# Start-up of a hand-synchronised two-layer attention kernel: weight loading and splitting in finer pieces, opening of the score banks, and the order of the first mask and value copies

A Trainium2 kernel in raw Bass, reviewed for correctness before it was run.

## The reference

~~~python
import numpy as np
import jax
import jax.numpy as jnp
def _softmax(x, axis=-1):
    return jax.nn.softmax(x, axis=axis)
def _gelu(x):
    return jax.nn.gelu(x, approximate=True)
def _silu(x):
    return jax.nn.silu(x)
def _sigmoid(x):
    return jax.nn.sigmoid(x)
def _layernorm(x, axis=-1, eps=1e-05):
    m = jnp.mean(x, axis=axis, keepdims=True)
    v = jnp.var(x, axis=axis, keepdims=True)
    return (x - m) / jnp.sqrt(v + eps)
def _scatter_add(tgt, idx, src, axis=0):
    return tgt.at[idx].add(src)
def _segment_sum(src, seg, n):
    return jax.ops.segment_sum(src, seg, n)
kernel_name = 'mk_xattn_seq_d2_seqx_r2_c2e7a7'
def setup_inputs(seed: int=0):
    np.random.seed(seed)
    _w = jnp.asarray
    def _rec_inputs():
        import jax
        import jax.numpy as jnp
        _rk = jax.random.key(seed)
        x = -0.000125 + 0.9999 * jax.random.normal(jax.random.fold_in(_rk, 1), (16, 256, 2048), jnp.float32)
        _lenS = 256 - jax.random.randint(jax.random.fold_in(_rk, 7), (16,), 0, max(1, 256 // 4) + 1, jnp.int32)
        _lenS2 = 256 - jax.random.randint(jax.random.fold_in(_rk, 8), (16,), 0, max(1, 256 // 4) + 1, jnp.int32)
        _ctx_4096P = jax.random.normal(jax.random.fold_in(_rk, 11), (16, 16, 2048), jnp.float32)
        _ctx_4096c = jax.random.dirichlet(jax.random.fold_in(_rk, 511), 0.3 * jnp.ones((16,), jnp.float32), (16, 256))
        _ctx_4096t = jnp.einsum('bsk,bkd->bsd', _ctx_4096c, _ctx_4096P)
        _ctx_4096t = _ctx_4096t * jax.lax.rsqrt(jnp.mean(jnp.square(_ctx_4096t)) + 1e-12) * 0.953939
        ctx_4096 = -1.52775e-05 + 0.999936 * (_ctx_4096t + 0.3 * jax.random.normal(jax.random.fold_in(_rk, 611), (16, 256, 2048), jnp.float32))
        _validS = jnp.arange(256)[None, :] < _lenS[:, None]
        _validS2 = jnp.arange(256)[None, :] < _lenS2[:, None]
        _causal = jnp.tril(jnp.ones((256, 256), dtype=bool))
        mask_Bx1x4096_ff1 = jnp.where(jnp.ones((16, 1, 2048), dtype=bool), 1.0, 0.0).astype(jnp.float32)
        return (x, ctx_4096, mask_Bx1x4096_ff1)
    x, ctx_4096, mask_Bx1x4096_ff1 = _rec_inputs()
    def _L0_xattn_setup():
        import jax, jax.numpy as jnp
        import numpy as np
        NUM_HEADS = 8
        EPS = 1e-05
        def _conv1x1(W, b, t):
            return jnp.einsum('oc,bcl->bol', W, t) + b[None, :, None]
        key = jax.random.key(seed)
        ks = jax.random.split(key, 12)
        B, C, E, L = (16, 256, 256, 2048)
        s = lambda k, shape, sc=1.0: jax.random.normal(k, shape, dtype=jnp.float32) * sc
        return {'x': s(ks[0], (B, E, L)), 'y': s(ks[1], (B, C, L)), 'Wq': s(ks[2], (E, C), 0.02), 'bq': jnp.zeros((E,), jnp.float32), 'Wk': s(ks[3], (E, C), 0.02), 'bk': jnp.zeros((E,), jnp.float32), 'Wv': s(ks[4], (E, E), 0.02), 'bv': jnp.zeros((E,), jnp.float32), 'Wo': s(ks[5], (E, E), 0.02), 'bo': jnp.zeros((E,), jnp.float32), 'gn_w': jnp.ones((E,), jnp.float32), 'gn_b': jnp.zeros((E,), jnp.float32)}
    _L0_xattn_all = _L0_xattn_setup()
    _L0_xattn_in = {k: v for k, v in _L0_xattn_all.items() if k in ('Wq', 'bq', 'Wk', 'bk', 'Wv', 'bv', 'Wo', 'bo', 'gn_w', 'gn_b')}
    del _L0_xattn_all
    def _L1_xattn_setup():
        import jax, jax.numpy as jnp
        import numpy as np
        NUM_HEADS = 8
        CHUNK = 64
        EPS = 1e-05
        NEG = -1000000000.0
        def _chunk_attn(q, k, v, masks, W_in, b_in, W_out, b_out):
            N, C, T = q.shape
            H, Dh = (NUM_HEADS, C // NUM_HEADS)
            nc = T // CHUNK
            Wq, Wk, Wv = jnp.split(W_in, 3, axis=0)
            bq, bk, bv = jnp.split(b_in, 3, axis=0)
            def proj(t, W, b):
                t = t.transpose(0, 2, 1) @ W.T + b
                return t.reshape(N, nc, CHUNK, H, Dh)
            qh = proj(q, Wq, bq)
            kh = proj(k, Wk, bk)
            vh = proj(v, Wv, bv)
            scale = 1.0 / jnp.sqrt(jnp.asarray(Dh, q.dtype))
            scores = jnp.einsum('bnqhd,bnkhd->bnhqk', qh, kh) * scale
            km = masks[:, 0, :].reshape(N, nc, CHUNK)
            scores = scores + jnp.where(km[:, :, None, None, :] > 0, 0.0, NEG)
            attn = jax.nn.softmax(scores, axis=-1)
            out = jnp.einsum('bnhqk,bnkhd->bnqhd', attn, vh).reshape(N, T, C)
            out = out @ W_out.T + b_out
            out = out.transpose(0, 2, 1) * masks
            return out
        key = jax.random.key(seed)
        ks = jax.random.split(key, 8)
        N, C, T = (4, 256, 2048)
        x = jax.random.normal(ks[0], (N, C, T), dtype=jnp.float32)
        q = jax.random.normal(ks[1], (N, C, T), dtype=jnp.float32)
        k = jax.random.normal(ks[2], (N, C, T), dtype=jnp.float32)
        v = jax.random.normal(ks[3], (N, C, T), dtype=jnp.float32)
        masks = jnp.ones((N, 1, T), dtype=jnp.float32)
        s = 1.0 / np.sqrt(C)
        W_in = jax.random.normal(ks[4], (3 * C, C), dtype=jnp.float32) * s
        b_in = jnp.zeros((3 * C,), dtype=jnp.float32)
        W_out = jax.random.normal(ks[5], (C, C), dtype=jnp.float32) * s
        b_out = jnp.zeros((C,), dtype=jnp.float32)
        return {'x': x, 'q': q, 'k': k, 'v': v, 'masks': masks, 'W_in': W_in, 'b_in': b_in, 'W_out': W_out, 'b_out': b_out}
    _L1_xattn_all = _L1_xattn_setup()
    _L1_xattn_in = {k: v for k, v in _L1_xattn_all.items() if k in ('W_in', 'b_in', 'W_out', 'b_out')}
    del _L1_xattn_all
    return {'x': x, 'ctx_4096': ctx_4096, 'mask_Bx1x4096_ff1': mask_Bx1x4096_ff1, 'L0_xattn_Wq': _L0_xattn_in['Wq'], 'L0_xattn_bq': _L0_xattn_in['bq'], 'L0_xattn_Wk': _L0_xattn_in['Wk'], 'L0_xattn_bk': _L0_xattn_in['bk'], 'L0_xattn_Wv': _L0_xattn_in['Wv'], 'L0_xattn_bv': _L0_xattn_in['bv'], 'L0_xattn_Wo': _L0_xattn_in['Wo'], 'L0_xattn_bo': _L0_xattn_in['bo'], 'L0_xattn_gn_w': _L0_xattn_in['gn_w'], 'L0_xattn_gn_b': _L0_xattn_in['gn_b'], 'L1_xattn_W_in': _L1_xattn_in['W_in'], 'L1_xattn_b_in': _L1_xattn_in['b_in'], 'L1_xattn_W_out': _L1_xattn_in['W_out'], 'L1_xattn_b_out': _L1_xattn_in['b_out']}
def reference(x, ctx_4096, mask_Bx1x4096_ff1, L0_xattn_Wq, L0_xattn_bq, L0_xattn_Wk, L0_xattn_bk, L0_xattn_Wv, L0_xattn_bv, L0_xattn_Wo, L0_xattn_bo, L0_xattn_gn_w, L0_xattn_gn_b, L1_xattn_W_in, L1_xattn_b_in, L1_xattn_W_out, L1_xattn_b_out):
    import jax
    import jax.numpy as jnp
    def _L0_xattn_ref(x, y, Wq, bq, Wk, bk, Wv, bv, Wo, bo, gn_w, gn_b):
        import jax, jax.numpy as jnp
        import numpy as np
        NUM_HEADS = 8
        EPS = 1e-05
        def _conv1x1(W, b, t):
            return jnp.einsum('oc,bcl->bol', W, t) + b[None, :, None]
        B, E, Lx = x.shape
        H = NUM_HEADS
        Dh = E // H
        q = _conv1x1(Wq, bq, y).reshape(B, H, Dh, -1)
        k = _conv1x1(Wk, bk, y).reshape(B, H, Dh, -1)
        v = _conv1x1(Wv, bv, x).reshape(B, H, Dh, Lx)
        scores = jnp.einsum('bhdl,bhel->bhde', q, k) / jnp.sqrt(jnp.float32(E))
        attn = jax.nn.softmax(scores, axis=-1)
        out = jnp.einsum('bhde,bhel->bhdl', attn, v).reshape(B, E, Lx)
        o = _conv1x1(Wo, bo, out) + x
        mu = jnp.mean(o, axis=(1, 2), keepdims=True)
        var = jnp.var(o, axis=(1, 2), keepdims=True)
        o_hat = (o - mu) * jax.lax.rsqrt(var + EPS)
        return o_hat * gn_w[None, :, None] + gn_b[None, :, None]
    def _L1_xattn_ref(x, q, k, v, masks, W_in, b_in, W_out, b_out):
        import jax, jax.numpy as jnp
        import numpy as np
        NUM_HEADS = 8
        CHUNK = 64
        EPS = 1e-05
        NEG = -1000000000.0
        def _chunk_attn(q, k, v, masks, W_in, b_in, W_out, b_out):
            N, C, T = q.shape
            H, Dh = (NUM_HEADS, C // NUM_HEADS)
            nc = T // CHUNK
            Wq, Wk, Wv = jnp.split(W_in, 3, axis=0)
            bq, bk, bv = jnp.split(b_in, 3, axis=0)
            def proj(t, W, b):
                t = t.transpose(0, 2, 1) @ W.T + b
                return t.reshape(N, nc, CHUNK, H, Dh)
            qh = proj(q, Wq, bq)
            kh = proj(k, Wk, bk)
            vh = proj(v, Wv, bv)
            scale = 1.0 / jnp.sqrt(jnp.asarray(Dh, q.dtype))
            scores = jnp.einsum('bnqhd,bnkhd->bnhqk', qh, kh) * scale
            km = masks[:, 0, :].reshape(N, nc, CHUNK)
            scores = scores + jnp.where(km[:, :, None, None, :] > 0, 0.0, NEG)
            attn = jax.nn.softmax(scores, axis=-1)
            out = jnp.einsum('bnhqk,bnkhd->bnqhd', attn, vh).reshape(N, T, C)
            out = out @ W_out.T + b_out
            out = out.transpose(0, 2, 1) * masks
            return out
        out = _chunk_attn(q, k, v, masks, W_in, b_in, W_out, b_out) + x
        mu = jnp.mean(out, axis=2, keepdims=True)
        var = jnp.mean(jnp.square(out - mu), axis=2, keepdims=True)
        return (out - mu) * jax.lax.rsqrt(var + EPS)
    x = _L0_xattn_ref(x, ctx_4096, L0_xattn_Wq, L0_xattn_bq, L0_xattn_Wk, L0_xattn_bk, L0_xattn_Wv, L0_xattn_bv, L0_xattn_Wo, L0_xattn_bo, L0_xattn_gn_w, L0_xattn_gn_b)
    x = _L1_xattn_ref(x, ctx_4096, ctx_4096, ctx_4096, mask_Bx1x4096_ff1, L1_xattn_W_in, L1_xattn_b_in, L1_xattn_W_out, L1_xattn_b_out)
    return x
_drawn_inputs = setup_inputs
def setup_inputs(seed=0):
    import zlib
    import numpy as np
    out = dict(_drawn_inputs(seed))
    spreads = {'L0_xattn_bq': (0.0, 0.1),
     'L0_xattn_bk': (0.0, 0.1),
     'L0_xattn_bv': (0.0, 0.8),
     'L0_xattn_bo': (0.0, 0.8),
     'L0_xattn_gn_w': (1.0, 0.2),
     'L0_xattn_gn_b': (0.0, 0.8),
     'L1_xattn_b_in': (0.0, 0.443),
     'L1_xattn_b_out': (0.0, 0.8)}
    factors = {}
    for name, (base, spread) in spreads.items():
        noise = np.random.default_rng([zlib.crc32(name.encode()), seed]).standard_normal(out[name].shape)
        drawn = base * np.exp(spread * noise) if base else spread * noise
        out[name] = jnp.asarray(drawn.astype(out[name].dtype))
    for name, factor in factors.items():
        out[name] = (out[name] * factor).astype(out[name].dtype)
    return out
~~~

## The kernel before

This version passed the check below.

Parts that the change does not touch are left out, as marked.

~~~python
import concourse.bass as bass
from concourse import mybir
from contextlib import ExitStack
F32 = mybir.dt.float32
F32R = mybir.dt.float32r
BF16 = mybir.dt.bfloat16
ALU = mybir.AluOpType
ACT = mybir.ActivationFunctionType
AX = mybir.AxisListType
P = 128
SAMPLES, E, L = 16, 256, 2048
HEADS, CHUNK, DH = 8, 64, 32
HALVES = E // P
BT = 512
BLOCKS = L // BT
PAIRS = BT // P
SLOTS = BLOCKS * PAIRS
HP = HEADS // 2
QUADS = BLOCKS // 2
EPS = 1e-5
UPPER = ((0, 0), (0, 1), (1, 1))
W_HALF = 2 * HALVES * E
NEG = -1e9
SCALE0 = 1.0 / E ** 0.5
SCALE1 = 1.0 / DH ** 0.5
OFF_HEAD = -3e38
Q_W, K_W, V_W, O_W = range(4)
C_IDENT, C_HEAD, C_RESID, C_MEAN, C_NEG = 0, P, 2 * P, 2 * P + 2 * E, 3 * P + 2 * E
C_ALL = C_NEG + P
V_BQ0, V_BV0, V_BO0, V_GW, V_GB, V_BQ1, V_BK1, V_BV1, V_BO1 = range(9)
S_GRAM = (1, 2, 4, 5)
S_HL, S_HLT, S_SUM, S_T1, S_SC, S_U, S_M, S_X, S_MX = 5, 6, 7, 8, 9, 10, 11, 11, 12
S_TAIL = 12
BEHIND_VALUES = (1, 3)
IN_SAMPLE = {(3, 0): 1}
IN_FIRST = {(0, 0): 4, (0, 1): 4, (1, 0): 4, (1, 1): 4, (2, 0): 4, (2, 1): 4}
X1_ORDER = ((0, 0), (2, 0), (3, 0), (0, 1), (1, 1), (2, 1), (3, 1))
T_Z, T_STORE = 3, (10, 12, 13, 14)
def build(nc, x, ctx, ctx_t, mask, w0, w1, cols, bk0, consts, out):
# ... lines 40 to 44 left out
    with es:
        def sb(name, shape, dt=F32):
            return es.enter_context(nc.sbuf_tensor(name, shape, dt))
        def sem(name):
            return es.enter_context(nc.semaphore(name))
# ... lines 50 to 74 left out
        blocked = sb("blocked", [P, 2, QUADS, P])
        prob = sb("prob", [P, 2, HP, QUADS, HALVES, P])
        prob_t = sb("prob_t", [P, HP, QUADS, HALVES, 2, CHUNK])
        row_max = sb("row_max", [P, 2, 2, 2 * HEADS])
        row_sum = sb("row_sum", [P, 2, 2, 2 * HEADS])
        row_inv = sb("row_inv", [P, 2, 2, 2 * HEADS])
        y_sums = sb("y_sums", [P, HALVES, BLOCKS])
        y_sum = sb("y_sum", [P, HALVES])
        y_sum_b = sb("y_sum_b", [P, HALVES, DH])
        work_a = sb("work_a", [P, HALVES, E])
        work_b = sb("work_b", [P, HALVES, E])
        hl = t1 = m_t = work_a
        gram = u0 = work_b
        v_row = sb("v_row", [P, HALVES, DH])
        a0 = sb("a0", [P, HALVES, DH])
        a0_wide = sb("a0_wide", [P, HALVES, P])
        a0_max = sb("a0_max", [P, HALVES])
        a0_sum = sb("a0_sum", [P, HALVES])
        m_hi = sb("m_hi", [P, HALVES, E], F32R)
        m_lo = sb("m_lo", [P, HALVES, E], F32R)
        o_bias = sb("o_bias", [P, HALVES])
        o_sb = sb("o_sb", [P, HALVES, L])
        u_sb = sb("u_sb", [P, HALVES, L])
        o_stats = sb("o_stats", [P, HALVES * BLOCKS, 6])
        o_mv = sb("o_mv", [P, 2])
        o_mu = sb("o_mu", [P, 1])
        o_dev = sb("o_dev", [P, 2])
        o_var = sb("o_var", [P, 1])
        o_rstd = sb("o_rstd", [P, 1])
        carrier = sb("carrier", [P, 4])
        power = sb("power", [P, HALVES])
        gn = sb("gn", [P, 2, HALVES])
        z_stats = sb("z_stats", [P, HALVES, BLOCKS, 6])
        z_mv = sb("z_mv", [P, HALVES, 2])
        z_var = sb("z_var", [P, HALVES])
        z_rstd = sb("z_rstd", [P, HALVES])
        z_neg_mean = sb("z_neg_mean", [P, HALVES])
        z_neg_shift = sb("z_neg_shift", [P, HALVES])
        s_ps = es.enter_context(nc.psum_tensor("s_ps", [P, HP, QUADS, HALVES, 2, CHUNK], F32))
        pt_ps = s_ps[:, :, :, :, :, :].rearrange("p i f g c k -> p i f g (c k)")
        av_ps = s_ps[:, 0:2].rearrange("p c f g e k -> p c (f g e k)").rearrange("p c (g j q) -> p c g j q", g=HALVES, j=PAIRS)
        pj_ps = [es.enter_context(nc.psum_tensor(f"pj_ps{i}", [P, 512], F32)) for i in range(2)]
        l0_ps = [es.enter_context(nc.psum_tensor(f"l0_ps{i}", [P, 512], F32)) for i in range(2)]
        wqk_in, wvo_in, cols_in, consts_in, w0_in = sem("wqk_in"), sem("wvo_in"), sem("cols_in"), sem("consts_in"), sem("w0_in")
        zeros_set, banks_open, mask_set = sem("zeros_set"), sem("banks_open"), sem("mask_set")
        consts_done = sem("consts_done")
        w_hi_done = sem("w_hi_done")
        w_lo_done = sem("w_lo_done")
        c1_ready, head_ones = sem("c1_ready"), sem("head_ones")
        y_in = [sem(f"y_in{i}") for i in range(2)]
        yt_in = [sem(f"yt_in{i}") for i in range(2)]
        x_in = [sem(f"x_in{i}") for i in range(2)]
        mask_b_in = [sem(f"mask_b_in{i}") for i in range(BLOCKS)]
        y_hi_done, y_lo_done = sem("y_hi_done"), sem("y_lo_done")
        yt_hi_done, yt_lo_done = sem("yt_hi_done"), sem("yt_lo_done")
        x_hi_done, x_lo_done = sem("x_hi_done"), sem("x_lo_done")
        blocked_done = sem("blocked_done")
        scores_ready, max_done, shifted = sem("scores_ready"), sem("max_done"), sem("shifted")
        exp_done, sum_done, inv_done = sem("exp_done"), sem("sum_done"), sem("inv_done")
        probs_done, transposed, pt_copied = sem("probs_done"), sem("transposed"), sem("pt_copied")
        av_ready, att_hi_done, att_lo_done = sem("av_ready"), sem("att_hi_done"), sem("att_lo_done")
        qkv_ready, qkv_copied = sem("qkv_ready"), sem("qkv_copied")
        wout_ready, u_done = sem("wout_ready"), sem("u_done")
        upper_done, lower_ready = sem("upper_done"), sem("lower_ready")
        gram_ready, hl_copied, gram_half = sem("gram_ready"), sem("hl_copied"), sem("gram_half")
        hlt_ready, gram_done = sem("hlt_ready"), sem("gram_done")
        y_sum_step, y_sum_done = sem("y_sum_step"), sem("y_sum_done")
        t1_ready, t1_done = sem("t1_ready"), sem("t1_done")
        sc0_ready, a0_step, a0_shift, a0_exp, a0_done = sem("sc0_ready"), sem("a0_step"), sem("a0_shift"), sem("a0_exp"), sem("a0_done")
        u0_ready, u0_copied = sem("u0_ready"), sem("u0_copied")
        m_ready, m_done, m_hi_done, m_lo_done, o_bias_done = sem("m_ready"), sem("m_done"), sem("m_hi_done"), sem("m_lo_done"), sem("o_bias_done")
        mx_ready, o_copied, o_stats_done = sem("mx_ready"), sem("o_copied"), sem("o_stats_done")
        o_aggr, mean_ready, dev_step, dev_done, var_ready = sem("o_aggr"), sem("mean_ready"), sem("dev_step"), sem("dev_done"), sem("var_ready")
        gn_step, gn_step2, gn_done, x1_done = sem("gn_step"), sem("gn_step2"), sem("gn_done"), sem("x1_done")
        power_set = sem("power_set")
        c1_done = sem("c1_done")
        z_done, z_stats_done, z_step, z_norm_step, z_rstd_done, z_norm_done = (
            sem("z_done"), sem("z_stats_done"), sem("z_step"), sem("z_norm_step"), sem("z_rstd_done"), sem("z_norm_done"))
        z_tail, final_done = sem("z_tail"), sem("final_done")
        z_pool, x1_tail, x1_own, z_neg_step, final_act, result_act = sem("z_pool"), sem("x1_tail"), sem("x1_own"), sem("z_neg_step"), sem("final_act"), sem("result_act")
        stored = [sem(f"stored{i}") for i in range(BLOCKS)]
        def count(n, per, i, inc=1):
            return n * (per * inc) + (i + 1) * inc
# ... lines 158 to 167 left out
            return x_hi, x_lo
        def over_samples(eng, body):
            for n in range(SAMPLES):
                body(n, n == 0, n == SAMPLES - 1)
        block = es.enter_context(nc.Block())
        @block.sync
        def _(sp):
            def load_y(n, b):
                if exists(n, 4, b - 2):
                    sp.wait_ge(y_hi_done, count(n, 4, b - 2))
                if exists(n, 4, b - 2):
                    sp.wait_ge(y_lo_done, count(n, 4, b - 2))
                sp.dma_start(y_raw[:, b % 2], y_d[n + b // 4][:, :, (b % 4) * BT:(b % 4 + 1) * BT]).then_inc(y_in[b % 2], 16)
            def load_yt(n, q):
                if exists(n, 4, q - 2):
                    sp.wait_ge(yt_hi_done, count(n, 4, q - 2))
                if exists(n, 4, q - 2):
                    sp.wait_ge(yt_lo_done, count(n, 4, q - 2))
                sp.dma_start(yt_raw[:, q % 2], yt_d[n + q // 4][:, (q % 4) * PAIRS:(q % 4 + 1) * PAIRS, :]).then_inc(yt_in[q % 2], 16)
            def load_x(n, q):
                if exists(n, 4, q - 2):
                    sp.wait_ge(x_hi_done, count(n, 4, q - 2))
                if exists(n, 4, q - 2):
                    sp.wait_ge(x_lo_done, count(n, 4, q - 2))
                sp.dma_start(x_raw[:, q % 2], x_d[n + q // 4][:, :, (q % 4) * BT:(q % 4 + 1) * BT]).then_inc(x_in[q % 2], 16)
            def load_mask_b(n, b):
                if exists(n, 8, 2 * (b - 4) + 1):
                    sp.wait_ge(u_done, count(n, 8, 2 * (b - 4) + 1))
                sp.dma_start(mask_b[:, b % 4], mask[n + b // 4][:, (b % 4) * BT:(b % 4 + 1) * BT].to_broadcast([P, BT])).then_inc(mask_b_in[b % 4], 16)
            def store(n, q):
                if n == SAMPLES - 2 and q >= 2:
                    sp.wait_ge(final_act, q - 1)
                elif q == 1:
                    sp.wait_ge(result_act, n + 1)
                else:
                    sp.wait_ge(final_done, count(n, 3, (0, 1, 1, 2)[q]))
                sp.dma_start(out_d[n][:, :, q * BT:(q + 1) * BT], o_sb[:, :, q * BT:(q + 1) * BT]).then_inc(stored[q], 16)
            w_raw = u_sb[:, :, :].rearrange("p h t -> p (h t)")
            load_y(0, 0)
            sp.dma_start(w_raw[:, 0:W_HALF], w1[:, 0:W_HALF]).then_inc(wqk_in, 16)
            sp.dma_start(col[:, :, :], cols).then_inc(cols_in, 16)
            sp.dma_start(w_raw[:, W_HALF:2 * W_HALF], w1[:, W_HALF:2 * W_HALF]).then_inc(wvo_in, 16)
            load_mask_b(0, 0)
            sp.dma_start(cst[:, :], consts).then_inc(consts_in, 16)
            load_y(0, 1)
            load_yt(0, 0)
            load_yt(0, 1)
            sp.dma_start(w0_sb[:, :, :, :], w0).then_inc(w0_in, 16)
            sp.dma_start(bk_row[:, :], bk0.to_broadcast([P, E])).then_inc(w0_in, 16)
            load_mask_b(0, 1)
            load_y(0, 2)
            load_x(0, 0)
            load_x(0, 1)
            def values_done(n, b):
                if exists(n, 4, b):
                    sp.wait_ge(av_ready, count(n, 4, b))
            def body(n, first, last):
                for s in range(SLOTS):
                    b, j = divmod(s, PAIRS)
                    if not first and s in T_STORE:
                        store(n - 1, T_STORE.index(s))
                    if j == 0:
                        if b in BEHIND_VALUES and not (last and b == BLOCKS - 1):
                            values_done(n, b - 1)
                        if s == S_GRAM[2] and not last:
                            load_yt(n, 4)
                        if not (last and b + 3 >= BLOCKS) and b != 3:
                            load_y(n, b + 3)
                        if not (last and b + 2 >= BLOCKS):
                            load_mask_b(n, b + 2)
                    for first_slot, load in ((S_GRAM[0], load_yt), (S_X, load_x)):
                        q = s - first_slot + 2
                        if last and load == load_x:
                            q = {10: 2, 13: 3}.get(s, 0)
                        if 2 <= q < 6 and not (last and q >= 4) and not (load == load_yt and q == 4):
                            load(n, q)
                    if s == SLOTS - 5 and not last:
                        load_y(n, 6)
            over_samples(sp, body)
# ... lines 247 to 263 left out
        def _(pe):
            mm = nc.tensor.matmul
            def three_pass(dst, parts, halved=0):
                todo = [(lh[a], rh[c]) for lh, rh in parts for a, c in ((0, 0), (0, 1), (1, 0))]
                for i, (lhs, rhs) in enumerate(todo):
                    for cut in (slice(0, 256), slice(256, 512)) if 1 <= i <= halved else (slice(None),):
                        last = mm(dst[:, cut], lhs, rhs[:, cut], start=i == 0, stop=i == len(todo) - 1)
                return last
# ... lines 272 to 275 left out
            def scores(n, b):
                pe.wait_ge(qkv_copied, count(n, 24, 6 * b + 3))
                pe.wait_ge(mask_set, count(n, 8, 2 * b + 1))
                for f in range(QUADS):
                    for g in range(HALVES):
                        for c in range(2):
                            for h in range(2):
                                t = 4 * f + 2 * h + c
                                cut = slice(t * CHUNK, (t + 1) * CHUNK)
                                for i in range(HP):
                                    rows = slice(DH * i, DH * i + DH)
                                    last = mm(s_ps[64 * h:64 * h + 64, i, f, g, c, :], q_s[rows, g, cut], k_s[rows, g, cut],
                                              start=False, stop=True, skip_group_check=True)
# ... lines 289 to 301 left out
            def values(n, b):
                pe.wait_ge(qkv_copied, count(n, 24, 6 * b + 5))
                pe.wait_ge(pt_copied, count(n, 16, 4 * b + 3))
                for j in range(PAIRS):
                    f, h = divmod(j, 2)
                    for g in range(HALVES):
                        for c in range(2):
                            rows = slice(CHUNK * c, CHUNK * c + CHUNK)
                            for i in range(HP):
                                o = g * P + DH * i
                                last = mm(av_ps[DH * i:DH * i + DH, c, g, j, :], v_s[rows, b % 2, j, o:o + DH],
# ... lines 313 to 316 left out
            def qk(n, b, which, g, weights_late=False):
# ... lines 318 to 328 left out
                if weights_late:
                    for i in range(HALVES):
                        mm(pj_ps[bank][:, :], w1_hi[:, which, i, 0:P], y_hi[:, b % 2, i, :], start=i == 0, stop=False)
                        mm(pj_ps[bank][:, :], w1_hi[:, which, i, 0:P], y_lo[:, b % 2, i, :], start=False, stop=False)
                    pe.wait_ge(w_lo_done, 1)
                    for i in range(HALVES):
                        last = mm(pj_ps[bank][:, :], w1_lo[:, which, i, 0:P], y_hi[:, b % 2, i, :], start=False, stop=i == 1)
# ... lines 336 to 339 left out
            def v(n, b, m):
                pe.wait_ge(qkv_copied, count(n, 24, 6 * b + (2 if m == 0 else 4)))
                for t in range(2):
                    cut = slice((2 * m + t) * P, (2 * m + t + 1) * P)
                    last = three_pass(pj_ps[0][:, t * E:(t + 1) * E],
                                      [((y_hi[:, b % 2, i, cut], y_lo[:, b % 2, i, cut]), wpair(V_W, i, 0, E)) for i in range(HALVES)])
# ... lines 346 to 402 left out
                            for h in range(4):
                                o = i * P + DH * h
                                last = mm(l0_ps[0][DH * h:DH * h + DH, i * DH:(i + 1) * DH], w0_sb[:, Q_W, k, o:o + DH], t1[:, k, o:o + DH],
                                          start=k == 0, stop=k == 1)
                    last.then_inc(sc0_ready, 1)
                elif s == S_U:
                    pe.wait_ge(a0_done, count(n, 1, 0))
                    for i in range(HALVES):
                        last = mm(l0_ps[1][:, i * E:(i + 1) * E], a0_wide[:, i, :], w0_sb[:, O_W, i, :], start=True, stop=True)
                    last.then_inc(u0_ready, 1)
                elif s == S_M:
                    pe.wait_ge(u0_copied, count(n, 1, 0))
                    for k in range(HALVES):
                        for i in range(HALVES):
                            mm(l0_ps[0][:, k * E:(k + 1) * E], w0_sb[:, V_W, i, k * P:(k + 1) * P], u0[:, i, :], start=i == 0, stop=i == 1)
                    for k in range(HALVES):
                        for i in range(HALVES):
                            last = mm(l0_ps[1][:, k:k + 1], u0[:, i, k * P:(k + 1) * P], col[:, V_BV0, i:i + 1], start=i == 0, stop=i == 1)
                    last.then_inc(m_ready, 1)
            def layer0_output(n, q):
                pe.wait_ge(x_hi_done, count(n, 4, q))
                pe.wait_ge(x_lo_done, count(n, 4, q))
                if q == 0:
                    pe.wait_ge(m_lo_done, count(n, 1, 0))
                for o in range(HALVES):
                    if q == 0 and o == 1:
                        pe.wait_ge(o_bias_done, count(n, 1, 0))
                    if exists(n, 8, 2 * q + o - 2):
                        pe.wait_ge(o_copied, count(n, 8, 2 * q + o - 2))
                    three_pass(l0_ps[o][:, :], [((m_hi[:, i, o * P:(o + 1) * P], m_lo[:, i, o * P:(o + 1) * P]), tuple(x[:, i, :] for x in x_parts(n, q)))
                                                for i in range(HALVES)]).then_inc(mx_ready, 1)
            def mean_over_partitions(n):
                pe.wait_ge(o_aggr, count(n, 1, 0))
                mm(l0_ps[0][:, 0:1], mean_mat, o_mv[:, 0:1], start=True, stop=True).then_inc(mean_ready, 1)
            def variance_over_partitions(n):
                pe.wait_ge(dev_done, count(n, 1, 0))
                mm(l0_ps[0][:, 1:2], mean_mat, o_dev[:, 1:2], start=True, stop=True).then_inc(var_ready, 1)
            pe.wait_ge(zeros_set, 1)
            zeros = prob[:, 0, 0].rearrange("p f g m -> p (f g m)")
            for i in range(5):
                last = mm(s_ps[:, i % HP].rearrange("p f g c k -> p (f g c k)"), zeros[:, 0:P], zeros, start=True, stop=True)
            last.then_inc(banks_open, 1)
            pe.wait_ge(w_hi_done, 1)
            qk(0, 0, Q_W, 0, weights_late=True)
            qk(0, 0, Q_W, 1)
            for g in range(2):
                qk(0, 0, K_W, g)
            pe.wait_ge(w_hi_done, 2)
            pe.wait_ge(w_lo_done, 2)
            for m in range(2):
                v(0, 0, m)
            pe.wait_ge(cols_in, 16)
            pe.wait_ge(wvo_in, 16)
            w_raw = u_sb[:, :, :].rearrange("p h t -> p (h t)")[:, 0:2 * W_HALF].rearrange("p (w h o) -> p w h o", w=4, h=HALVES)
            for o in range(HALVES):
                for i in range(HALVES):
                    last = mm(l0_ps[0][:, o:o + 1], w_raw[:, O_W, i, o * P:(o + 1) * P], col[:, V_BV1, i:i + 1], start=i == 0, stop=i == 1)
            last.then_inc(c1_ready, 1)
            scores(0, 0)
            pe.wait_ge(w0_in, 2 * 16)
            def body(n, first, last):
                for s in range(S_TAIL if last else SLOTS):
                    b, j = divmod(s, PAIRS)
                    ahead = not (last and b + 1 >= BLOCKS)
                    behind = not (first and b == 0)
                    if j == 0:
                        if behind:
                            transpose(n, b - 1, 0)
                        if ahead:
                            qk(n, b + 1, Q_W, 0)
                        if behind:
                            transpose(n, b - 1, 1)
                        if s == S_MX:
                            layer0_output(n, 0)
                        if ahead:
                            qk(n, b + 1, Q_W, 1)
                        if s == S_GRAM[2]:
                            gram_part(n, 2)
                        if s == 0 and not first:
                            mean_over_partitions(n - 1)
                        if behind:
                            values(n, b - 1)
                        if s == 0 and not first:
                            variance_over_partitions(n - 1)
                        if s == S_MX:
                            layer0_output(n, 1)
                    elif j == 1:
                        if ahead:
# ... lines 491 to 540 left out
        def _(act):
            copy = nc.scalar.copy
            def split_y(n, b):
                act.wait_ge(y_in[b % 2], count(n, 2, b // 2, 16))
# ... lines 545 to 553 left out
            def split_yt(n, q):
                act.wait_ge(yt_in[q % 2], count(n, 2, q // 2, 16))
                if exists(n, 4, q - 1):
                    act.wait_ge(gram_ready, count(n, 4, q - 1))
                copy(yt_hl[:, :, 0, :], yt_raw[:, q % 2]).then_inc(yt_hi_done, 1)
            def split_x(n, q):
                act.wait_ge(x_in[q % 2], count(n, 2, q // 2, 16))
# ... lines 561 to 564 left out
                elif exists(n, 8, 2 * (q - 1) + 1):
                    act.wait_ge(mx_ready, count(n, 8, 2 * (q - 1) + 1))
                copy(x_parts(n, q)[0][:, :, :], x_raw[:, q % 2]).then_inc(x_hi_done, 1)
            def copy_q(n, b, g):
                act.wait_ge(qkv_ready, count(n, 24, 6 * b + g))
# ... lines 570 to 573 left out
            def copy_k(n, b, g):
                act.wait_ge(qkv_ready, count(n, 24, 6 * b + 2 + g))
                nc.scalar.activation(k_s[:, g, :], pj_ps[g][:, :], ACT.Identity, bias=col[:, V_BK1, g:g + 1]).then_inc(qkv_copied, 1)
            def copy_v(n, b, m):
                act.wait_ge(qkv_ready, count(n, 24, 6 * b + 4 + m))
                if m == 0:
                    if exists(n, 4, b - 2):
                        act.wait_ge(av_ready, count(n, 4, b - 2))
                copy(v_s[:, b % 2, 2 * m:2 * m + 2, :].rearrange("p t o -> p (t o)"), pj_ps[0][:, :]).then_inc(qkv_copied, 1)
            def copy_pt(n, b, e):
                for i in (2 * e, 2 * e + 1):
                    act.wait_ge(transposed, count(n, 16, 4 * b + i))
                    copy(prob_t[:, i].rearrange("p f g h q -> p (f g h q)"), pt_ps[:, i].rearrange("p f g m -> p (f g m)")).then_inc(pt_copied, 1)
            def exponents(n, u):
                act.wait_ge(shifted, count(n, 8, u))
# ... lines 589 to 591 left out
            def preset_mask(n, u):
# ... lines 593 to 602 left out
                for i in (2 * e, 2 * e + 1):
                    last = copy(pt_ps[:, i], blocked[:, b % 2].unsqueeze(2).to_broadcast([P, QUADS, HALVES, P]))
                last.then_inc(mask_set, 1)
            def group_normed(n, q):
# ... lines 607 to 613 left out
            def copy_att(n, b):
# ... lines 615 to 619 left out
                for g in range(HALVES):
                    last = copy(att_parts(n, b)[0][:, g, :].rearrange("p (j c q) -> p c j q", j=PAIRS, c=2), av_ps[:, :, g, :, :])
                last.then_inc(att_hi_done, 1)
            def layer0_exponents(n):
                act.wait_ge(a0_shift, count(n, 1, 0))
                for i in range(HALVES):
                    last = nc.scalar.activation(a0[:, i, :], a0[:, i, :], ACT.Exp, bias=a0_max[:, i:i + 1], scale=SCALE0,
                                                accum_out=a0_sum[:, i:i + 1])
                last.then_inc(a0_exp, 1)
            def copy_output(n, q, halves=(0, 1)):
                if exists(n - 1, 1, 0):
                    act.wait_ge(stored[q], count(n - 1, 1, 0, 16))
                if q == 0:
                    act.wait_ge(o_bias_done, count(n, 1, 0))
                for o in halves:
                    act.wait_ge(mx_ready, count(n, 8, 2 * q + o))
                    nc.scalar.activation(o_sb[:, o, q * BT:(q + 1) * BT], l0_ps[o][:, :], ACT.Identity,
                                         bias=o_bias[:, o:o + 1]).then_inc(o_copied, 1)
            def result(q, o):
                cut = o_sb[:, o, q * BT:(q + 1) * BT]
                return nc.scalar.activation(cut, cut, ACT.Identity, scale=z_rstd[:, o:o + 1], bias=z_neg_shift[:, o:o + 1])
            def normed_half(n, q, o):
                act.wait_ge(o_stats_done, count(n, 8, 2 * q + o))
                cut = o_sb[:, o, q * BT:(q + 1) * BT]
                nc.scalar.activation(cut, cut, ACT.Identity, scale=gn[:, 0, o:o + 1], bias=gn[:, 1, o:o + 1]).then_inc(x1_tail, 1)
            def copy_hl(n):
                act.wait_ge(gram_ready, count(n, 4, 3))
                for i in range(HALVES):
                    last = copy(hl[:, i, :], l0_ps[i][:, E:2 * E])
                last.then_inc(hl_copied, 1)
            def copy_lower(n):
                act.wait_ge(lower_ready, count(n, 1, 0))
                copy(gram[:, 1, 0:P], l0_ps[0][:, E:E + P]).then_inc(gram_done, 1)
            def copy_u0(n):
                act.wait_ge(u0_ready, count(n, 1, 0))
                copy(u0[:, :, :], l0_ps[1][:, :].rearrange("p (i o) -> p i o", i=HALVES)).then_inc(u0_copied, 1)
            w_raw = u_sb[:, :, :].rearrange("p h t -> p (h t)")
            w_hi = w1_hi[:, :, :, :].rearrange("p w h o -> p (w h o)")
            split_y(0, 0)
            act.wait_ge(wqk_in, 16)
            copy(w_hi[:, 0:W_HALF], w_raw[:, 0:W_HALF]).then_inc(w_hi_done, 1)
            act.wait_ge(wvo_in, 16)
            copy(w_hi[:, W_HALF:2 * W_HALF], w_raw[:, W_HALF:2 * W_HALF]).then_inc(w_hi_done, 1)
            act.wait_ge(cols_in, 16)
            for g in range(2):
                copy_q(0, 0, g)
            split_y(0, 1)
            for g in range(2):
                copy_k(0, 0, g)
            preset_mask(0, 0)
            preset_mask(0, 1)
            for m in range(2):
                copy_v(0, 0, m)
            split_yt(0, 0)
            act.wait_ge(w0_in, 2 * 16)
            for h in range(4):
                rows = slice(DH * h, DH * h + DH)
                last = nc.scalar.mul(bk_l[rows, :, :], bk_row[rows, :].rearrange("p (i o) -> p i o", i=HALVES)[:, :, rows], float(L))
            last.then_inc(consts_done, 1)
            def body(n, first, last):
                for s in range(S_TAIL if last else SLOTS):
                    b, j = divmod(s, PAIRS)
                    ahead = not (last and b + 1 >= BLOCKS)
                    behind = not (first and b == 0)
                    if j == 0:
                        if behind:
                            copy_pt(n, b - 1, 0)
                        if ahead:
                            copy_q(n, b + 1, 0)
                        if behind:
                            copy_pt(n, b - 1, 1)
                        if s == S_MX:
                            copy_output(n, 0)
                            split_x(n, 1)
                        if ahead:
                            copy_q(n, b + 1, 1)
                        if behind:
                            exponents(n, 2 * b + 1)
                        else:
                            exponents(0, 0)
                        if s == S_GRAM[3] - 1:
                            split_yt(n, 3)
                        if ahead and behind:
                            preset_mask(n, 2 * (b + 1) + 1)
                        if not first and s == 4:
                            group_normed(n - 1, 1)
                    elif j == 1:
                        if behind:
                            copy_att(n, b - 1)
                        if s == S_MX + 1:
                            copy_output(n, 1)
                        if s == S_MX + 1:
# ... lines 712 to 726 left out
                    elif j == 2:
                        if s == S_SC + 1:
                            layer0_exponents(n)
                        if ahead:
                            copy_v(n, b + 1, 0)
                        if s == S_X - 1:
                            split_x(n, 0)
# ... lines 734 to 749 left out
                        if ahead:
                            copy_v(n, b + 1, 1)
                        if not first and s == S_U:
                            act.wait_ge(z_norm_done, n)
# ... lines 754 to 794 left out
        def _(dve):
# ... lines 796 to 806 left out
            def flags(n, b):
# ... lines 808 to 810 left out
                for h in range(2):
                    rows = slice(64 * h, 64 * h + 64)
                    last = nc.vector.tensor_scalar(blocked[rows, b % 2], mask_b[rows, b % 4, :].rearrange("p (f h m) -> p f h m", f=QUADS, h=2)[:, :, h, :],
                                                   0.0, NEG / SCALE1, ALU.is_le, ALU.mult)
# ... lines 815 to 922 left out
            def join_half(n, q, o):
                if (q, o) == (1, 0):
                    dve.wait_ge(x1_own, 1)
                else:
                    dve.wait_ge(x1_tail, X1_ORDER.index((q, o)) + 1)
                dve.wait_ge(u_done, count(n, 8, 2 * q + o))
                cut = slice(q * BT, (q + 1) * BT)
                tt(o_sb[:, o, cut], o_sb[:, o, cut], u_sb[:, o, cut], ALU.add).then_inc(z_tail, 1)
            def stats_of_half(n, q, o):
                nc.vector.bn_stats(z_stats[:, o, q, :], o_sb[:, o, q * BT:(q + 1) * BT]).then_inc(z_stats_done, 1)
            def stats_half(n, q, o, k):
                dve.wait_ge(z_tail, k)
                stats_of_half(n, q, o)
            def norm_half(n, o):
                dve.wait_ge(z_stats_done, 8 * n + 4 * (o + 1))
                nc.vector.tensor_copy(carrier[:, 0:1], ident[:, 0:1])
                nc.vector.bn_aggr(z_mv[:, o, :], z_stats[:, o, :, :].rearrange("p a b -> p (a b)")).then_inc(z_step, 1)
                dve.wait_ge(z_step, n + o + 1)
                nc.vector.tensor_scalar(z_var[:, o:o + 1], z_mv[:, o, 1:2], EPS, None, ALU.add).then_inc(z_norm_step, 1)
                nc.vector.tensor_scalar(z_neg_mean[:, o:o + 1], z_mv[:, o, 0:1], -1.0, None, ALU.mult).then_inc(z_neg_step, 1)
            def instance_norm(n):
                dve.wait_ge(z_stats_done, count(n, 8, 7))
                nc.vector.tensor_copy(carrier[:, 0:1], ident[:, 0:1])
                for o in range(HALVES):
                    last = nc.vector.bn_aggr(z_mv[:, o, :], z_stats[:, o, :, :].rearrange("p a b -> p (a b)"))
                last.then_inc(z_step, 1)
                dve.wait_ge(z_step, count(n, 1, 0))
                nc.vector.tensor_scalar(z_var[:, :], z_mv[:, :, 1], EPS, None, ALU.add).then_inc(z_norm_step, 1)
                nc.vector.tensor_scalar(z_neg_mean[:, :], z_mv[:, :, 0], -1.0, None, ALU.mult).then_inc(z_neg_step, 1)
            def result(n, q):
                if q == 0:
                    dve.wait_ge(z_norm_done, n + 1)
                for o in range(HALVES):
                    cut = o_sb[:, o, q * BT:(q + 1) * BT]
                    last = nc.vector.tensor_scalar(cut, cut, z_rstd[:, o:o + 1], z_neg_shift[:, o:o + 1], ALU.mult, ALU.add)
                last.then_inc(final_done, 1)
            w_raw = u_sb[:, :, :].rearrange("p h t -> p (h t)")
            w_hi, w_lo = w1_hi[:, :, :, :].rearrange("p w h o -> p (w h o)"), w1_lo[:, :, :, :].rearrange("p w h o -> p (w h o)")
            split_y(0, 0)
            for i in range(2):
                cut = slice(i * W_HALF, (i + 1) * W_HALF)
                dve.wait_ge(w_hi_done, i + 1)
                tt(w_lo[:, cut], w_raw[:, cut], w_hi[:, cut], ALU.subtract).then_inc(w_lo_done, 1)
            flags(0, 0)
            split_y(0, 1)
            split_yt(0, 0)
            dve.wait_ge(consts_in, 16)
            nc.vector.tensor_scalar(head_mask, head_mask, 0.0, None, ALU.is_ge).then_inc(head_ones, 1)
            dve.wait_ge(head_ones, 1)
            dve.wait_ge(c1_ready, 1)
            tt(c1[:, :], l0_ps[0][:, 0:HALVES], col[:, V_BO1, :], ALU.add).then_inc(c1_done, 1)
            dve.wait_ge(c1_done, 1)
            dve.wait_ge(consts_done, 1)
            for e in range(2):
                top(0, e)
                shift(0, e)
            def body(n, first, last):
                for s in range(S_TAIL if last else SLOTS):
                    b, j = divmod(s, PAIRS)
                    ahead = not (last and b + 1 >= BLOCKS)
                    behind = not (first and b == 0)
                    if j == 0:
                        if not (first and b < 2):
                            branch(n, b - 2, 1)
                        if s == 0 and not first:
                            group_mean(n - 1)
                            split_yt(n, 0)
                        if s == S_GRAM[2]:
                            split_yt(n, 2)
                        if ahead:
                            flags(n, b + 1)
                        sums(n, 2 * b)
                        if s == 0 and not first:
                            group_deviation(n - 1)
                        if s == S_MX:
                            stats_of_o(n, 0)
                            split_x(n, 1)
                        if not first and s == S_T1:
                            stats_of_z(n - 1, 2)
                            stats_of_z(n - 1, 3)
# ... lines 1003 to 1110 left out
        def _(pool):
# ... lines 1112 to 1126 left out
            def join(n, q):
                pool.wait_ge(x1_done, count(n, 4, q))
                pool.wait_ge(u_done, count(n, 8, 2 * q + 1))
                cut = slice(q * BT, (q + 1) * BT)
                nc.gpsimd.tensor_tensor(o_sb[:, :, cut], o_sb[:, :, cut], u_sb[:, :, cut], ALU.add).then_inc(z_done, 1)
            def instance_norm(n):
# ... lines 1133 to 1137 left out
            def instance_norm_half(n, o):
                cut = slice(o, o + 1)
                pool.wait_ge(z_norm_step, n + o + 1)
                nc.gpsimd.tensor_tensor(z_rstd[:, cut], z_var[:, cut], power[:, cut], ALU.pow).then_inc(z_rstd_done, 1)
# ... lines 1142 to 1169 left out
def kernel(x, ctx_4096, mask_Bx1x4096_ff1, L0_xattn_Wq, L0_xattn_bq, L0_xattn_Wk, L0_xattn_bk, L0_xattn_Wv, L0_xattn_bv,
# ... lines 1171 to 1179 left out
    w0 = np.stack([halves(np.asarray(L0_xattn_Wq).T), halves(np.asarray(L0_xattn_Wk).T), halves(L0_xattn_Wv),
                   halves(np.asarray(L0_xattn_Wo).T)], axis=1)
    w1 = np.zeros((P, HALVES * L), np.float32)
    w1[:, :4 * HALVES * E] = np.stack([halves(w_in[:E].T), halves(w_in[E:2 * E].T), halves(w_in[2 * E:].T),
                                       halves(np.asarray(L1_xattn_W_out).T)], axis=1).reshape(P, -1)
    cols = np.stack([halves(v)[:, :, 0] for v in (L0_xattn_bq, L0_xattn_bv, L0_xattn_bo, L0_xattn_gn_w, L0_xattn_gn_b,
# ... lines 1186 to 1198 left out
    given = {
        "x": np.asarray(x), "ctx": np.asarray(ctx_4096), "ctx_t": np.asarray(ctx_4096).transpose(0, 2, 1),
        "mask": np.asarray(mask_Bx1x4096_ff1), "w0": w0, "w1": w1, "cols": cols,
        "bk0": np.asarray(L0_xattn_bk).reshape(1, E), "consts": consts,
    }
    nc = bacc.Bacc("TRN2", target_bir_lowering=False, num_devices=1, dynamic_dma_scratch_size=1024)
    arrays, args = {}, {}
    for name, a in given.items():
        arrays[f"in_{name}"] = np.ascontiguousarray(a)
        args[name] = nc.dram_tensor(f"in_{name}", a.shape, mybir.dt.float32, kind="ExternalInput").ap()
    args["out"] = nc.dram_tensor("out_z", (SAMPLES, E, L), mybir.dt.float32, kind="ExternalOutput").ap()
# ... lines 1210 to 1212 left out
~~~

## The change

The change shortens the time before the first sample's attention can start. The combined query and key weight load becomes two loads, each with its own semaphore, so the high/low split and the first query projection need only the query weights. The matmuls that open the score banks drop to one per bank. On ScalarE the first value copy moves ahead of the second mask preset, so TensorE gets its projection bank back sooner.

~~~diff
--- before.py
+++ after.py
@@ -114,9 +114,10 @@
         pt_ps = s_ps[:, :, :, :, :, :].rearrange("p i f g c k -> p i f g (c k)")
         av_ps = s_ps[:, 0:2].rearrange("p c f g e k -> p c (f g e k)").rearrange("p c (g j q) -> p c g j q", g=HALVES, j=PAIRS)
         pj_ps = [es.enter_context(nc.psum_tensor(f"pj_ps{i}", [P, 512], F32)) for i in range(2)]
         l0_ps = [es.enter_context(nc.psum_tensor(f"l0_ps{i}", [P, 512], F32)) for i in range(2)]
-        wqk_in, wvo_in, cols_in, consts_in, w0_in = sem("wqk_in"), sem("wvo_in"), sem("cols_in"), sem("consts_in"), sem("w0_in")
+        wqk_in = [sem("wq_in"), sem("wk_in")]
+        wvo_in, cols_in, consts_in, w0_in = sem("wvo_in"), sem("cols_in"), sem("consts_in"), sem("w0_in")
         zeros_set, banks_open, mask_set = sem("zeros_set"), sem("banks_open"), sem("mask_set")
         consts_done = sem("consts_done")
         w_hi_done = sem("w_hi_done")
         w_lo_done = sem("w_lo_done")
@@ -203,9 +204,10 @@
                     sp.wait_ge(final_done, count(n, 3, (0, 1, 1, 2)[q]))
                 sp.dma_start(out_d[n][:, :, q * BT:(q + 1) * BT], o_sb[:, :, q * BT:(q + 1) * BT]).then_inc(stored[q], 16)
             w_raw = u_sb[:, :, :].rearrange("p h t -> p (h t)")
             load_y(0, 0)
-            sp.dma_start(w_raw[:, 0:W_HALF], w1[:, 0:W_HALF]).then_inc(wqk_in, 16)
+            for i in range(2):
+                sp.dma_start(w_raw[:, i * W_HALF // 2:(i + 1) * W_HALF // 2], w1[:, i * W_HALF // 2:(i + 1) * W_HALF // 2]).then_inc(wqk_in[i], 16)
             sp.dma_start(col[:, :, :], cols).then_inc(cols_in, 16)
             sp.dma_start(w_raw[:, W_HALF:2 * W_HALF], w1[:, W_HALF:2 * W_HALF]).then_inc(wvo_in, 16)
             load_mask_b(0, 0)
             sp.dma_start(cst[:, :], consts).then_inc(consts_in, 16)
@@ -438,18 +440,20 @@
                 pe.wait_ge(dev_done, count(n, 1, 0))
                 mm(l0_ps[0][:, 1:2], mean_mat, o_dev[:, 1:2], start=True, stop=True).then_inc(var_ready, 1)
             pe.wait_ge(zeros_set, 1)
             zeros = prob[:, 0, 0].rearrange("p f g m -> p (f g m)")
-            for i in range(5):
+            for i in range(HP):
                 last = mm(s_ps[:, i % HP].rearrange("p f g c k -> p (f g c k)"), zeros[:, 0:P], zeros, start=True, stop=True)
             last.then_inc(banks_open, 1)
             pe.wait_ge(w_hi_done, 1)
             qk(0, 0, Q_W, 0, weights_late=True)
             qk(0, 0, Q_W, 1)
+            pe.wait_ge(w_hi_done, 2)
+            pe.wait_ge(w_lo_done, 2)
             for g in range(2):
                 qk(0, 0, K_W, g)
-            pe.wait_ge(w_hi_done, 2)
-            pe.wait_ge(w_lo_done, 2)
+            pe.wait_ge(w_hi_done, 3)
+            pe.wait_ge(w_lo_done, 3)
             for m in range(2):
                 v(0, 0, m)
             pe.wait_ge(cols_in, 16)
             pe.wait_ge(wvo_in, 16)
@@ -655,10 +659,12 @@
                 copy(u0[:, :, :], l0_ps[1][:, :].rearrange("p (i o) -> p i o", i=HALVES)).then_inc(u0_copied, 1)
             w_raw = u_sb[:, :, :].rearrange("p h t -> p (h t)")
             w_hi = w1_hi[:, :, :, :].rearrange("p w h o -> p (w h o)")
             split_y(0, 0)
-            act.wait_ge(wqk_in, 16)
-            copy(w_hi[:, 0:W_HALF], w_raw[:, 0:W_HALF]).then_inc(w_hi_done, 1)
+            for i in range(2):
+                act.wait_ge(wqk_in[i], 16)
+                cut = slice(i * W_HALF // 2, (i + 1) * W_HALF // 2)
+                copy(w_hi[:, cut], w_raw[:, cut]).then_inc(w_hi_done, 1)
             act.wait_ge(wvo_in, 16)
             copy(w_hi[:, W_HALF:2 * W_HALF], w_raw[:, W_HALF:2 * W_HALF]).then_inc(w_hi_done, 1)
             act.wait_ge(cols_in, 16)
             for g in range(2):
@@ -666,11 +672,11 @@
             split_y(0, 1)
             for g in range(2):
                 copy_k(0, 0, g)
             preset_mask(0, 0)
+            copy_v(0, 0, 0)
             preset_mask(0, 1)
-            for m in range(2):
-                copy_v(0, 0, m)
+            copy_v(0, 0, 1)
             split_yt(0, 0)
             act.wait_ge(w0_in, 2 * 16)
             for h in range(4):
                 rows = slice(DH * h, DH * h + DH)
@@ -958,10 +964,9 @@
                 last.then_inc(final_done, 1)
             w_raw = u_sb[:, :, :].rearrange("p h t -> p (h t)")
             w_hi, w_lo = w1_hi[:, :, :, :].rearrange("p w h o -> p (w h o)"), w1_lo[:, :, :, :].rearrange("p w h o -> p (w h o)")
             split_y(0, 0)
-            for i in range(2):
-                cut = slice(i * W_HALF, (i + 1) * W_HALF)
+            for i, cut in enumerate((slice(0, W_HALF // 2), slice(W_HALF // 2, W_HALF), slice(W_HALF, 2 * W_HALF))):
                 dve.wait_ge(w_hi_done, i + 1)
                 tt(w_lo[:, cut], w_raw[:, cut], w_hi[:, cut], ALU.subtract).then_inc(w_lo_done, 1)
             flags(0, 0)
             split_y(0, 1)
~~~

## The check

The check is the build for the chip, then a run in the instruction-level simulator with its race detector on. The run must end, and the outputs must be finite and agree with the reference within bounds. The ways it can end:

A. it passes
B. a data race: two accesses to the same memory (SBUF, PSUM or DRAM) that nothing orders, a PSUM bank conflict among them
C. a semaphore race: a wait that different increments can meet, or an increment or clear that is not ordered with a wait and can change what the wait sees
D. deadlock or hang: instructions wait on each other for ever, whether the build finds the cycle, the simulator stops, or the run times out
E. NaN or inf turns up in an output or on the way
F. wrong values: finite, but they differ from the reference by more than the check allows
G. a read of memory that was never written or still holds another tile's data, or an access out of bounds
H. the build refuses the kernel: no space, an operand or instruction that the hardware rules do not allow, or a check of the builder such as low-precision accumulation
I. the chip stops the program with an error

## The review, before the run

**Weight slices.** `W_HALF = 2 * HALVES * E` is 1024, so `i * W_HALF // 2` parses as `(i * W_HALF) // 2` and gives 0, 512 and 1024. The host stacks four weights of 2 × 256 columns, and `w1_hi` flattens as `(w h o)`. Q is therefore columns 0–511, K is 512–1023, and V and O are 1024–2047. The DMA, ScalarE and VectorE cuts all match these borders, with no gap or overlap.

**Load semaphores.** Each of `wqk_in[0]` and `wqk_in[1]` receives one DMA's 16, and ScalarE waits for 16 on each. No increment of another load can meet either wait. The shared-semaphore hazard in the Trainium skill's "DMA: Bandwidth & Descriptors" does not arise. The names `wq_in` and `wk_in` are new, and the kernel's roughly 100 semaphores are below the 256 on the core, of which some are reserved.

**w_hi_done.** ScalarE now increments it three times, in the order Q, K, V/O. VectorE's enumerate waits for 1, 2 and 3 before reading the matching `w_raw` and `w_hi` cuts. Each `w_raw` read is ordered after its DMA through ScalarE's own wait.

**w_lo_done.** VectorE makes three increments. On TensorE:
- `qk(0, 0, Q_W, 0, weights_late=True)` needs only Q-high after `w_hi_done >= 1`, and waits `w_lo_done, 1` before Q-low.
- `qk(0, 0, Q_W, 1)` uses other columns of the same Q slice, 0–511, and is covered by program order.
- The K projections follow the new waits for 2 on both semaphores.
- `v(0, 0, m)` follows waits for 3 on both, so the old final value was raised everywhere it is visible. Later uses of w1 are on the same in-order engine.

**Reuse of u_sb (holds w_raw).** The readers are ScalarE's copies, VectorE's subtractions and TensorE's `c1` matmuls. VectorE has waited for `w_hi_done` 3 and for `c1_ready` before its loop body. TensorE still waits `wvo_in` before reading the O columns.

**Bank opening.** `s_ps` holds 2·2·2·64 = 512 fp32 per index of HP, which is one 2 KiB bank, so there are four banks. The old `range(5)` with `i % HP` touched 0, 1, 2, 3, 0, and the fifth pass only repeated bank 0. `range(HP)` still gives every bank a `start=True` matmul over 128 partitions and 512 columns. All the written bits that the `start=False` score matmuls need are therefore set. TensorE matmuls complete in order, so the last one's `banks_open` covers the earlier three.

**ScalarE reorder.** This is the place that deserves the least trust, because it changes which engine waits for which.
- `copy_v(0, 0, 0)` waits `qkv_ready >= 5`. TensorE's `v(0, 0, 0)` needs `qkv_copied >= 3`, which ScalarE's `copy_k` gave earlier, and weight counts of 3, which come from earlier ScalarE work and from VectorE before `flags`.
- `v(0, 0, 1)` waits `qkv_copied >= 5`, met by the moved `copy_v`. That copy sits behind only `preset_mask(0, 0)`, whose input comes from VectorE's `flags(0, 0)`, which sits after the weight subtractions and before any VectorE wait on `c1_ready`.
- `preset_mask(0, 1)` and `copy_v(0, 0, 1)` then follow. No cycle exists.
- The increment order within `qkv_copied` and within `mask_set` is unchanged. `scores(0, 0)` waits `mask_set >= 2` itself, so it does not rely on the old position of the value copies.

**Bank overlap.** `preset_mask(0, 1)` writes score banks 2 and 3 while TensorE may write `pj_ps[0]` or `l0_ps[0]`, which are different banks. `v(0, 0, 1)` rewrites `pj_ps[0]` only after the first value copy has completed.

**Numerics and legality.** The operations, dtypes and accumulation passes are the same. The narrower copies are plain 512-column slices. The zero operand is still guarded by `zeros_set`.

**Residual risk.** A wait in an omitted section could still use the old count 2, or the old scalar `wqk_in`. Every use in the sections shown has been converted.

Chances: A 94%, B 2%, C 0.5%, D 1%, E 0.3%, F 0.7%, G 0.5%, H 0.9%, I 0.1%.

Forecast: A.

## The result

The version passed the check. It also gave the right result on a Trainium2 chip.

## An earlier try

An earlier version of this change failed with a semaphore race:

~~~text
SemaphoreRace: Activation (I-18283) waits for semaphore $100 wqk_in >= 16, which can be met by SP (I-53) (incremented it to 16) and also by SP (I-54) (incremented it to 32): on hardware the wait may pass after either.
~~~

From that version to this one:

~~~diff
--- before.py
+++ after.py
@@ -109,19 +109,20 @@
         z_var = sb("z_var", [P, HALVES])
         z_rstd = sb("z_rstd", [P, HALVES])
         z_neg_mean = sb("z_neg_mean", [P, HALVES])
         z_neg_shift = sb("z_neg_shift", [P, HALVES])
         s_ps = es.enter_context(nc.psum_tensor("s_ps", [P, HP, QUADS, HALVES, 2, CHUNK], F32))
         pt_ps = s_ps[:, :, :, :, :, :].rearrange("p i f g c k -> p i f g (c k)")
         av_ps = s_ps[:, 0:2].rearrange("p c f g e k -> p c (f g e k)").rearrange("p c (g j q) -> p c g j q", g=HALVES, j=PAIRS)
         pj_ps = [es.enter_context(nc.psum_tensor(f"pj_ps{i}", [P, 512], F32)) for i in range(2)]
         l0_ps = [es.enter_context(nc.psum_tensor(f"l0_ps{i}", [P, 512], F32)) for i in range(2)]
-        wqk_in, wvo_in, cols_in, consts_in, w0_in = sem("wqk_in"), sem("wvo_in"), sem("cols_in"), sem("consts_in"), sem("w0_in")
+        wqk_in = [sem("wq_in"), sem("wk_in")]
+        wvo_in, cols_in, consts_in, w0_in = sem("wvo_in"), sem("cols_in"), sem("consts_in"), sem("w0_in")
         zeros_set, banks_open, mask_set = sem("zeros_set"), sem("banks_open"), sem("mask_set")
         consts_done = sem("consts_done")
         w_hi_done = sem("w_hi_done")
         w_lo_done = sem("w_lo_done")
         c1_ready, head_ones = sem("c1_ready"), sem("head_ones")
         y_in = [sem(f"y_in{i}") for i in range(2)]
         yt_in = [sem(f"yt_in{i}") for i in range(2)]
         x_in = [sem(f"x_in{i}") for i in range(2)]
         mask_b_in = [sem(f"mask_b_in{i}") for i in range(BLOCKS)]
@@ -199,19 +200,19 @@
                     sp.wait_ge(final_act, q - 1)
                 elif q == 1:
                     sp.wait_ge(result_act, n + 1)
                 else:
                     sp.wait_ge(final_done, count(n, 3, (0, 1, 1, 2)[q]))
                 sp.dma_start(out_d[n][:, :, q * BT:(q + 1) * BT], o_sb[:, :, q * BT:(q + 1) * BT]).then_inc(stored[q], 16)
             w_raw = u_sb[:, :, :].rearrange("p h t -> p (h t)")
             load_y(0, 0)
             for i in range(2):
-                sp.dma_start(w_raw[:, i * W_HALF // 2:(i + 1) * W_HALF // 2], w1[:, i * W_HALF // 2:(i + 1) * W_HALF // 2]).then_inc(wqk_in, 16)
+                sp.dma_start(w_raw[:, i * W_HALF // 2:(i + 1) * W_HALF // 2], w1[:, i * W_HALF // 2:(i + 1) * W_HALF // 2]).then_inc(wqk_in[i], 16)
             sp.dma_start(col[:, :, :], cols).then_inc(cols_in, 16)
             sp.dma_start(w_raw[:, W_HALF:2 * W_HALF], w1[:, W_HALF:2 * W_HALF]).then_inc(wvo_in, 16)
             load_mask_b(0, 0)
             sp.dma_start(cst[:, :], consts).then_inc(consts_in, 16)
             load_y(0, 1)
             load_yt(0, 0)
             load_yt(0, 1)
             sp.dma_start(w0_sb[:, :, :, :], w0).then_inc(w0_in, 16)
             sp.dma_start(bk_row[:, :], bk0.to_broadcast([P, E])).then_inc(w0_in, 16)
@@ -654,19 +655,19 @@
                 act.wait_ge(lower_ready, count(n, 1, 0))
                 copy(gram[:, 1, 0:P], l0_ps[0][:, E:E + P]).then_inc(gram_done, 1)
             def copy_u0(n):
                 act.wait_ge(u0_ready, count(n, 1, 0))
                 copy(u0[:, :, :], l0_ps[1][:, :].rearrange("p (i o) -> p i o", i=HALVES)).then_inc(u0_copied, 1)
             w_raw = u_sb[:, :, :].rearrange("p h t -> p (h t)")
             w_hi = w1_hi[:, :, :, :].rearrange("p w h o -> p (w h o)")
             split_y(0, 0)
             for i in range(2):
-                act.wait_ge(wqk_in, 16 * (i + 1))
+                act.wait_ge(wqk_in[i], 16)
                 cut = slice(i * W_HALF // 2, (i + 1) * W_HALF // 2)
                 copy(w_hi[:, cut], w_raw[:, cut]).then_inc(w_hi_done, 1)
             act.wait_ge(wvo_in, 16)
             copy(w_hi[:, W_HALF:2 * W_HALF], w_raw[:, W_HALF:2 * W_HALF]).then_inc(w_hi_done, 1)
             act.wait_ge(cols_in, 16)
             for g in range(2):
                 copy_q(0, 0, g)
             split_y(0, 1)
             for g in range(2):
~~~

## Which parts matter

Each of these was run through the same check:

- the change without its part at lines 448 to 451 (from `for g in range(2):`) of the kernel before: failed with a data race ("RaceCondition: Single-core race (core 0) / READ(w1_lo) without proper synchronization with prior op WRITE(w1_lo) which is DVE instruction #3, but this READ is only synchronized with DVE instructions through #2. / Prior Instruction I-22136 : DVE TensorTensor wait:S[w_hi_done]>=2 out=[dt.float32r@w1_lo_set+512:[[2048, 128], [1, 512]]] in=[dt.float32@u_sb_set+512:[[4096, 128], [1, 512]], dt.float32r@w1_hi_set+512:[[2048, 128], [1, 512]]] op=AluOpType.subtract  update:S[w_lo_done]++1")

## Why

**Two loads, two semaphores.** The query and key weights now arrive by two DMAs, and ScalarE can start on the query half before the key half has landed. Each load increments its own semaphore, `.then_inc(wqk_in[i], 16)`, and ScalarE waits `act.wait_ge(wqk_in[i], 16)`. Only one DMA can meet each wait.

The earlier try decides this point. It put both loads on one `wqk_in` and waited for `16 * (i + 1)`. The tool refused it, because the wait for 16 "can be met by SP (I-53) (incremented it to 16) and also by SP (I-54)". The Trainium skill's "DMA: Bandwidth & Descriptors" gives the reason: a DMA runs on up to 16 engines that finish independently. A shared count can therefore fill while part of the first transfer is still missing. The kernel still keeps two loads on `w0_in`, but its visible users wait for `2 * 16`, the full total, which says that both loads have landed.

**Split counters stay shared.** `w_hi_done` has three increments, all from ScalarE copies in program order. `w_lo_done` has three, all from VectorE subtractions in program order. Counts 1, 2 and 3 therefore mean Q, K and V/O. Neither counter has DMA increments.

**TensorE's raised waits.** `weights_late=True` with `pe.wait_ge(w_lo_done, 1)` now covers only columns 0 to 511. The K projections need the inserted waits for 2, and the value projections need 3.

The run with the part at line 448 left out decides this too. It failed on a read of `w1_lo` against the write at `w1_lo_set+512`, 512 columns wide. That is the K slice, VectorE instruction #3, while the read was synchronised only through #2. The wait text `pe.wait_ge(w_lo_done, 2)` already stood in the old kernel, but it stood after the K projections and counted halves.

The `w_lo_done` wait is the binding one. VectorE waits `w_hi_done, i + 1` before each subtraction, so `w_lo_done >= 2` already implies `w_hi_done >= 2`. Dropping only the new `w_hi_done` waits was not run.

**Slices.** `W_HALF` is 1024, and `i * W_HALF // 2` gives borders 0, 512 and 1024. The DMA, the ScalarE copies and the VectorE cuts all use these borders. A different border on one engine would put columns under the wrong count (not run).

**Bank opening.** One index of `s_ps` holds 2·2·2·64 = 512 fp32 values, which is one bank. `range(5)` with `i % HP` touched banks 0, 1, 2, 3, 0. `range(HP)` touches each once, with `start=True` over all 128 partitions. Matmuls complete in order, so `banks_open` on the last covers all four. `range(3)` would leave the last bank without its opening matmul (not run).

**ScalarE order.** The `qkv_copied` counts are 1 and 2 for Q, 3 and 4 for K, 5 and 6 for V. `v(0, 0, 0)` waits for 3 and `v(0, 0, 1)` for 5. The first value copy still follows both `copy_k` calls.

Had it moved above them, it would wait for `qkv_ready` 5. On TensorE that increment comes from `v(0, 0, 0)`, which first waits for the third `qkv_copied`. On ScalarE that third increment would stand behind the waiting copy, so neither could go on (not run). `scores(0, 0)` waits for `mask_set` 2 itself, so the scores do not start before the second preset, although it now stands behind the value copy.

**Not settled.** No run isolates the bank opening or the ScalarE order. For those the evidence is the pass of the whole version and the reading above. No timing is shown, so the gain is unknown.

## On a chip

This version also gave the right result on a Trainium2 chip. A simulator pass alone does not show in what state a kernel finds the PSUM written-bits, which on a chip start as the previous kernel left them (the Trainium skill's "PSUM — Partial Sum Buffer"). By the code, the four `start=True` matmuls give every score bank a known state first; how the chip times the two weight loads rests on nothing shown.

## The review in hindsight

The forecast of A was right. Two steps decided it.

The first was "Each of `wqk_in[0]` and `wqk_in[1]` receives one DMA's 16", with the remark that no other load can meet either wait. That is the point at which the earlier try failed. The second was "The K projections follow the new waits for 2 on both semaphores", and the run without that part raced on `w1_lo`.

The runs shown do not bear out the ranking, though none of them tests the reorder alone. The review called the ScalarE reorder "the place that deserves the least trust", but the failures shown, both of other versions, lie in the load semaphores and in the new TensorE waits. It named the shared-semaphore hazard for the loads, but did not say what a missing TensorE wait would expose. The counts put it in view: with the old TensorE waits kept, `w_lo_done` 1 would no longer cover columns 512 to 1023, which the K projections read. The review's trace of the `qkv_copied` counts through the reorder holds up.

## What to carry to other kernels

When one load is cut into several so that work can start on the first piece, give each DMA its own semaphore; while both are in flight on a shared one, a wait for less than the full total can pass before the first piece has landed. When a producer's step is cut finer, the counts on its completion semaphore change meaning from that step on: recount each wait, and add one before each consumer whose data the old count no longer covers. Here ScalarE's copies share `w_hi_done` and VectorE's subtractions share `w_lo_done`, which the check accepted; DMAs issued by one engine may finish out of order, so the same does not carry over to them.
